# A change to a kernel

A Trainium2 kernel in raw Bass. Each change is traced through the code before it is run; then its result is given, and at the end why.

## The inputs

From the reference program:

~~~python
kernel_name = 'mk_vit_tower_d2_tok_img768_r4_bd6747'
~~~

The reference program's inputs, by name, type and shape:

~~~text
x: float32 [16, 3, 96, 96]
L0_tok_ln_gamma: float32 [3840]
L0_tok_ln_beta: float32 [3840]
L0_tok_W: float32 [192, 3840]
L0_tok_b: float32 [192]
L0_attn_Wqkv: float32 [576, 192]
L0_attn_Wproj: float32 [192, 192]
L0_attn_bproj: float32 [192]
L0_attn_s_q: float32 []
L0_attn_s_k: float32 []
L0_attn_s_v: float32 []
L0_attn_s_attn: float32 []
L0_attn_s_after: float32 []
L0_ffn_router_w: float32 [192, 8]
L0_ffn_router_b: float32 [8]
L0_ffn_w1: float32 [8, 192, 512]
L0_ffn_w2: float32 [8, 192, 512]
L0_ffn_w3: float32 [8, 512, 192]
L1_attn_ln1_w: float32 [192]
L1_attn_ln1_b: float32 [192]
L1_attn_ln2_w: float32 [192]
L1_attn_ln2_b: float32 [192]
L1_attn_in_proj_w: float32 [902, 192]
L1_attn_conv_w: float32 [512, 4]
L1_attn_conv_b: float32 [512]
L1_attn_dt_bias: float32 [6]
L1_attn_A_log: float32 [6]
L1_attn_D_skip: float32 [6]
L1_attn_ssm_norm_w: float32 [384]
L1_attn_out_proj_w: float32 [192, 384]
L1_attn_fc1_w: float32 [768, 192]
L1_attn_fc2_w: float32 [192, 384]
L1_ffn_router_w: float32 [8, 192]
L1_ffn_Wg: float32 [8, 768, 192]
L1_ffn_Wu: float32 [8, 768, 192]
L1_ffn_Wd: float32 [8, 192, 768]
~~~

## The kernel

This version passes the check below. Parts that the changes do not touch are left out, as marked.

~~~python
from contextlib import ExitStack
import numpy as np
import concourse.bass as bass
from concourse import mybir
ALU = mybir.AluOpType
ACT = mybir.ActivationFunctionType
F32 = mybir.dt.float32
BF16 = mybir.dt.bfloat16
I32 = mybir.dt.int32
U32 = mybir.dt.uint32
AX = mybir.AxisListType
P = 128
IMGS, CH, SIDE, PATCH = 16, 3, 96, 16
GRID = SIDE // PATCH
NTOK = GRID * GRID
T = IMGS * NTOK
TT = (T + P - 1) // P
TPAD = TT * P
LAST = T - (TT - 1) * P
D, DH, DM = 192, 96, 2
HB = IMGS // 2 * NTOK
WIN = GRID + 1
NWIN = IMGS * WIN * WIN
NCH = CH * 2 * 4
NALL = NCH + CH * 2
RING = 12
KTOK = PATCH * PATCH * CH * 5
PAIRS = IMGS // 2
HEADS, HD = 12, 16
HH = HEADS // 2
QLO, QHI, AHI = -4.0, 3.0, 7.0
MAGIC = 12582912.0
EPS = 1e-5
E = 8
SSH, SSD, SSN = 6, 64, 64
DI = SSH * SSD
DC = 4
HP = DI // P
SEG = NTOK + DC - 1
M1_TILES = (T + E * (P - 1)) // P
M2_TILES = (2 * T + E * (P - 1)) // P
M1_H, M2_H = 512, 768
WARM_START, WARM_SCORES, WARM_SORTED, WARM_NORM = 20, 6, 9, 12
TILE_BANK = (4, 5, 6, 7, 1)
SUMS = 8
N_CONST = 28
W2 = 2 * HH * NTOK
SEGW = SSH * NTOK
def token_sums(eng, first, src, row, tot, step):
    w = src.rearrange("p y (r x) -> p (y r) x", x=WIN)
    step(eng.tensor_tensor(row.rearrange("p y r x -> p (y r) x"), w[:, :, 0:GRID], w[:, :, 1:WIN], ALU.add))
    r = row.rearrange("p y (b r) x -> p y b (r x)", r=WIN)
    t = tot[:, 0:T].rearrange("p (b n) -> p b n", n=NTOK)
    step(eng.tensor_tensor(t, r[:, 0, :, 0:NTOK], r[:, 0, :, GRID:GRID + NTOK], ALU.add))
    step(eng.tensor_tensor(t, t, r[:, 1, :, 0:NTOK], ALU.add))
    step(eng.tensor_tensor(t, t, r[:, 1, :, GRID:GRID + NTOK], ALU.add))
    for wy in range(2):
        for xh in range(2):
            half = slice(64 * xh, 64 * xh + 64)
            c = src[half, 1 - wy].rearrange("p (b r x) -> p b r x", r=WIN, x=WIN)
            c = c[:, :, wy:wy + GRID, 1 - xh:1 - xh + GRID]
            th = tot[half, 0:T].rearrange("p (b r x) -> p b r x", r=GRID, x=GRID)
            step(eng.tensor_tensor(th, th, c, ALU.add))
def build(nc, A, out):
    with ExitStack() as ctx:
        def sb(name, shape, dt=F32, scope=ctx):
            return scope.enter_context(nc.sbuf_tensor(name, shape, dt))
        ps = ctx.enter_context(nc.psum_tensor("ps", [P, 8, 512], F32))
        def row_of(b, n, parts=P):
            return ps[0:parts, b:b + n, :].rearrange("p b n -> p (b n)")
        def two_halves(b, parts=P):
            return ps[0:parts, b:b + 2, 0:HB]
        def scratch(name, n, dt):
            return nc.dram_tensor(name, (n * P, D), dt, kind="Internal").ap()
        sorted_x = [scratch("sorted_x0", M1_TILES, F32), scratch("sorted_x1", M2_TILES, F32)]
        sorted_y = [scratch("sorted_y0", M1_TILES, BF16), scratch("sorted_y1", M2_TILES, F32)]
        ident = sb("ident", [P, P])
        identb = sb("identb", [P, P], BF16)
        ones = sb("ones", [P, P])
        onesb = sb("onesb", [P, P], BF16)
        earlier = sb("earlier", [P, P], BF16)
# ... lines 82 to 87 left out
        inv_k = sb("inv_k", [P, 1])
        eps_t = sb("eps_t", [P, 1])
        magic_t = sb("magic_t", [P, 1])
        neg_magic = sb("neg_magic", [P, 1])
        zeros = sb("zeros", [P, D])
        ones8 = sb("ones8", [P, E])
        busy = sb("busy", [P, 512], BF16)
        wqkv = sb("wqkv", [DH, DM, 3 * D])
# ... lines 96 to 113 left out
        arena = ExitStack()
# ... lines 115 to 117 left out
        w3 = [sb(f"w3_{i}", [P, M2_H // P, D]) for i in range(2)]
        h = sb("h", [P, TT, D])
        hb = sb("hb", [P, TT, D])
        xn = sb("xn", [P, TT, D])
        xt = sb("xt", [DH, DM, TPAD])
        xtp = sb("xtp", [DH, DM, IMGS, 64])
        st6 = sb("st6", [P, TT, 6])
# ... lines 125 to 142 left out
        pick = sb("pick", [P, 2, TT, E])
        slotf = sb("slotf", [P, 2, TT])
        slot = sb("slot", [P, 2, TT], I32)
        teb = sb("teb", [1, M2_TILES, E])
        tef = sb("tef", [1, M2_TILES])
        te = sb("te", [1, M2_TILES], I32)
        gsum = sb("gsum", [P, TT])
        gate = sb("gate", [P, 2, TT])
        arena = ExitStack()
# ... lines 152 to 160 left out
        tot = sb("tot", [P, 2, TPAD], scope=arena)
# ... lines 162 to 169 left out
        arena = ExitStack()
# ... lines 171 to 178 left out
        pre = sb("pre", [P, 2, W2], scope=arena)
# ... lines 180 to 184 left out
        rsc = sb("rsc", [P, 5], scope=arena)
        c_sc = sb("c_sc", [P, 4], scope=arena)
        arena.close()
        arena = ExitStack()
        xg = sb("xg", [P, M2_TILES, D], scope=arena)
        xgt = sb("xgt", [DH, DM, M2_TILES * P], scope=arena)
        sg = sb("sg", [P, 2, M2_H // 2], scope=arena)
        ht = sb("ht", [P, 2, M2_H // 2], scope=arena)
        ysb = [sb("ysb0", [P, 2, D], BF16, scope=arena), sb("ysb1", [P, 2, D], scope=arena)]
        yg = [sb("yg0", [P, 1, TT, D], BF16, scope=arena), sb("yg1", [P, 2, TT, D], scope=arena)]
        arena.close()
        arena = ExitStack()
# ... lines 197 to 217 left out
        S = {n: ctx.enter_context(nc.semaphore(n)) for n in """
            d_gam d_x0 d_x1 d_x2 d_w0 d_w1 d_w2 d_wu d_att d_ssm d_zero1 d_zero2 d_out
            d_scat1 d_scat2 d_xg0 d_xg1 d_xg2 d_xg3 d_w12a d_w12b d_w3a d_w3b d_ya d_yb d_yg
            g_const g_pad g_sq a_beta g_wout g_hb g_ssm
            v_c v_rs v_top a_cv a_dtr a_ssr v_wug v_weff v_st v_acc v_h v_bn v_mv v_xn v_xt v_qe v_ki v_vi v_pre v_clip v_oi v_ot
            v_var v_v2 v_lg v_oh v_slot v_te v_gt v_ht v_cv v_u v_one v_la g_av v_gm v_mix v_dtx v_ys v_yz
            v_x2 v_fc v_cs
            a_sq a_xp a_s12 a_std a_xt a_qf a_vf a_at a_of a_ot a_ex a_gt a_sg a_y a_cp a_z a_xs a_dt
            a_dec a_ysq a_fc
# ... lines 227 to 230 left out
        d_y = (S["d_ya"], S["d_yb"])
        MOE = (dict(n=M1_TILES, hid=M1_H, k=1, w12=A["m1_w12"], w3=A["m1_w3"], before=0),
               dict(n=M2_TILES, hid=M2_H, k=2, w12=A["m2_w12"], w3=A["m2_w3"], before=M1_TILES))
        N_ATT, N_SSM, N_FIRST = 16 * 7, 16 * 13, 10
        block = ctx.enter_context(nc.Block())
        @block.sync
        def _(sp):
            def load(dst, src, s):
                sp.dma_start(dst, src).then_inc(S[s], 16)
            load(gam[:], A["gam"], "d_gam")
            load(bet[:], A["bet"], "d_gam")
            load(wall[:, NCH:NALL, :], A["w_un"], "d_wu")
            for c in range(CH):
                load(wall[:, 8 * c:8 * c + 8, :], A["w_sh"][:, 8 * c:8 * c + 8, :], f"d_w{c}")
                load(xw[:, c], A["xw"][:, c], f"d_x{c}")
            for dst, name in ((wqkv, "wqkv"), (wproj, "wproj"), (bproj, "bproj"), (scales, "scales"),
                              (tok_b, "tok_b"), (rw[0], "rw1"), (rb1, "rb1")):
                load(dst[:], A[name], "d_att")
            for dst, name in ((rw[1], "rw2"), (inproj, "inproj"), (convw, "convw"), (convb, "convb"),
                              (dskip, "dskip"), (dtb, "dtb"), (alog, "alog"), (normw, "normw"),
                              (outproj, "outproj"), (fc1, "fc1"), (fc2, "fc2"), (ln1, "ln1"), (ln2, "ln2")):
                load(dst[:], A[name], "d_ssm")
            sp.wait_ge(S["g_const"], 1)
            for m in range(2):
                load(sorted_x[m].rearrange("(n p) d -> p n d", p=P),
                     zeros[:].unsqueeze(1).broadcast_to([P, MOE[m]["n"], D]), f"d_zero{m + 1}")
            def experts_io(m):
                r = MOE[m]
                n, hid, before = r["n"], r["hid"], r["before"]
                def expert(j):
                    return sp.value_load(te[0:1, bass.ds(j, 1)], min_val=0, max_val=E - 1)
                def up_weights(e, b):
                    sp.dma_start(w12[b][:, :, 0:2 * hid],
                                 r["w12"][bass.ds(e, 1)].rearrange("e p m n -> (e p) m n")).then_inc(d_w12[b], 16)
                def down_weights(e, b):
                    sp.dma_start(w3[b][:, 0:hid // P, :],
                                 r["w3"][bass.ds(e, 1)].rearrange("e p c n -> (e p) c n")).then_inc(d_w3[b], 16)
                sp.wait_ge(S["v_te"], m + 1)
                for b in range(2):
                    e = expert(b)
                    up_weights(e, b)
                    down_weights(e, b)
                sp.wait_ge(S[f"d_scat{m + 1}"], 16 * TT * r["k"])
                q = n // 4
                for i in range(4):
                    load(xg[:, q * i:q * i + q, :],
                         sorted_x[m].rearrange("(n p) d -> p n d", p=P)[:, q * i:q * i + q, :], f"d_xg{i}")
                with sp.Fori(1, n // 2) as i:
                    for b in range(2):
                        e = expert(i * 2 + b)
                        sp.wait_ge(S["p_gu"], i * 4 + (2 * b - 2 + 2 * before))
                        up_weights(e, b)
                        sp.wait_ge(S["p_y"], i * 2 + (b - 1 + before))
                        down_weights(e, b)
            experts_io(0)
            experts_io(1)
            for t in range(TT):
                rows = P if t < TT - 1 else LAST
                sp.wait_ge(S["v_h"], 4 * TT + 2 * t + 2)
                load(out[t * P:t * P + rows, :], h[0:rows, t, :], "d_out")
            sp.wait_ge(S["d_out"], 16 * TT)
        @block.gpsimd
        def _(pool):
            g = nc.gpsimd
            made = [0]
            def const(ins):
                made[0] += 1
                ins.then_inc(S["g_const"], 1)
                pool.wait_ge(S["g_const"], made[0])
            const(g.memset(zeros[:], 0.0))
            const(g.memset(ones[:], 1.0))
            const(g.memset(inv_k[:], 1.0 / KTOK))
            const(g.memset(eps_t[:], EPS))
# ... lines 304 to 310 left out
            assert made[0] == N_FIRST
            g.memset(xt[:, :, T:TPAD], 0.0).then_inc(S["g_pad"], 1)
            g.memset(xtp[:, :, :, NTOK:64], 0.0).then_inc(S["g_pad"], 1)
            n_sq = [0]
            def step(ins):
                n_sq[0] += 1
                ins.then_inc(S["g_sq"], 1)
                pool.wait_ge(S["g_sq"], n_sq[0])
            pool.wait_ge(S["a_sq"], 2)
            step(g.tensor_tensor(xsq[:, 0], xsq[:, 0], xsq[:, 1], ALU.add))
            pool.wait_ge(S["a_sq"], 3)
            step(g.tensor_tensor(xsq[:, 0], xsq[:, 0], xsq[:, 2], ALU.add))
            token_sums(g, 0, xsq[:, 0], row[:, 1], tot[:, 1], step)
# ... lines 324 to 347 left out
                         allow_small_or_imprecise_dtypes=True))
            const(g.iota(iota_t[:], pattern=[[1, M2_TILES], [0, E]], base=0, channel_multiplier=0,
                         allow_small_or_imprecise_dtypes=True))
            assert made[0] == N_CONST
            pool.wait_ge(S["v_h"], TT)
            g.memset(ki[:, :, :, NTOK:64], 0.0).then_inc(S["g_pad"], 1)
            g.memset(vi[:], 0.0).then_inc(S["g_pad"], 1)
            g.memset(at[:, :, W2:512], 0.0).then_inc(S["g_pad"], 1)
            g.memset(ot[:, :, T:TPAD], 0.0).then_inc(S["g_pad"], 1)
            pool.wait_ge(S["d_att"], N_ATT)
            g.tensor_tensor(hb[:], h[:], bproj[:].unsqueeze(1).broadcast_to([P, TT, D]), ALU.add)\
                .then_inc(S["g_hb"], 1)
            pool.wait_ge(S["d_ssm"], N_SSM)
            g.tensor_tensor(outproj[:], outproj[:], normw[:].unsqueeze(2).broadcast_to([P, HP, D]), ALU.mult)\
                .then_inc(S["g_wout"], 1)
            def experts_io(m):
                r = MOE[m]
                n, before = r["n"], r["before"]
                pool.wait_ge(S["v_slot"], m + 1)
                pool.wait_ge(S["v_xn"], TT * (2 if m == 0 else 6))
                pool.wait_ge(S[f"d_zero{m + 1}"], 16)
                for k in range(r["k"]):
                    for t in range(TT):
                        rows = P if t < TT - 1 else LAST
                        g.indirect_dma_start(
                            sorted_x[m], bass.IndirectOffsetOnAxis(ap=slot[0:rows, k, t:t + 1], axis=0),
                            xn[0:rows, t, :], None).then_inc(S[f"d_scat{m + 1}"], 16)
                with pool.Fori(0, n // 2) as i:
                    for b in range(2):
                        pool.wait_ge(S["a_y"], i * 2 + (b + 1 + before))
                        dst = sorted_y[m].rearrange("(n p) d -> n p d", p=P)[bass.ds(i * 2 + b, 1)]
                        g.dma_start(dst.rearrange("n p d -> (n p) d"), ysb[m][:, b, :]).then_inc(d_y[b], 16)
                for b in range(2):
                    pool.wait_ge(d_y[b], 8 * (n + before))
                for t in range(TT):
                    for k in range(r["k"]):
                        rows = P if t < TT - 1 else LAST
                        g.indirect_dma_start(
                            yg[m][0:rows, k, t, :], None, sorted_y[m],
                            bass.IndirectOffsetOnAxis(ap=slot[0:rows, k, t:t + 1], axis=0))\
                            .then_inc(S["d_yg"], 16)
            experts_io(0)
            pool.wait_ge(S["v_h"], 3 * TT)
            g.memset(xpad[:, :, :, 0:DC - 1], 0.0).then_inc(S["g_ssm"], 1)
            g.memset(xst[:, :, :, NTOK:64], 0.0).then_inc(S["g_ssm"], 1)
            g.memset(bt[:, :, NTOK:64], 0.0).then_inc(S["g_ssm"], 1)
            g.memset(yt[:, :, T:TPAD], 0.0).then_inc(S["g_ssm"], 1)
            g.memset(dtr[:, :, NTOK:64], 0.0).then_inc(S["g_ssm"], 1)
            g.memset(ssr[:, T:TPAD], 0.0).then_inc(S["g_ssm"], 1)
            pool.wait_ge(S["v_la"], 1)
            g.tensor_tensor(av[:].rearrange("p j h n -> p (j h) n"),
                            dtw[:, 1].rearrange("p j h -> p (j h)").unsqueeze(2)
                            .broadcast_to([P, PAIRS * SSH, NTOK]),
                            upto[:].unsqueeze(1).broadcast_to([P, PAIRS * SSH, NTOK]), ALU.mult)\
                .then_inc(S["g_av"], 1)
            pool.wait_ge(S["v_x2"], TT)
            g.tensor_tensor(hb[:], h[:], x2[:], ALU.add).then_inc(S["g_hb"], 1)
            experts_io(1)
        @block.scalar
        def _(act):
# ... lines 408 to 434 left out
            def deviations(i):
                for t in range(TT):
                    act.wait_ge(S["v_mv"], TT * (i - 1) + t + 1)
                    a.activation(std[:, t:t + 1], mv[:, t, 1:2], ACT.Sqrt, bias=eps_t[:])\
                        .then_inc(S["a_std"], 1)
            def transposed(i, padded=False, ln=None):
                act.wait_ge(S["p_tr"], 2 * i - 1)
                act.wait_ge(S["g_pad"], 2)
                src = row_of(0, 2, DH)[:, 0:T]
                dst = xt[:, 0, 0:T]
                if padded:
                    src = src.rearrange("p (b n) -> p b n", n=NTOK)
                    dst = xtp[:, 0, :, 0:NTOK]
                if ln is None:
                    a.copy(dst, src).then_inc(S["a_xt"], 1)
                else:
                    act.wait_ge(S["d_ssm"], N_SSM)
                    a.activation(dst, src, ACT.Identity, bias=ln[:, 1, 0:1],
                                 scale=ln[:, 0, 0:1]).then_inc(S["a_xt"], 1)
# ... lines 454 to 456 left out
            for r in range(4):
# ... lines 458 to 462 left out
                a.activation(qf[:, r, :].rearrange("p (b n) -> p b n", b=2), two_halves(4 + 2 * (r % 2), DH),
                             ACT.Identity,
                             bias=magic_t[0:DH, :], scale=rsc[0:DH, r // 2:r // 2 + 1]).then_inc(S["a_qf"], 1)
            act.wait_ge(S["g_pad"], 6)
            for j in range(PAIRS):
# ... lines 468 to 472 left out
            for q in range(4):
                act.wait_ge(S["p_av"], 2 * q + 2)
                a.activation(of[:, 2 * q:2 * q + 2, :].rearrange("p j d -> p (j d)"), ps[:, q, 0:2 * D],
                             ACT.Identity, bias=magic_t[:], scale=c_sc[:, 1:2]).then_inc(S["a_of"], 1)
            act.wait_ge(S["p_otr"], 1)
            a.copy(ot[:, 0, 0:T].rearrange("p (b n) -> p b n", n=NTOK),
                   ps[0:DH, 4, :].bitcast(BF16).rearrange("p (b n) -> p b n", n=64)[:, :, 0:NTOK])\
                .then_inc(S["a_ot"], 1)
            def experts(m):
                r = MOE[m]
                n, half, before = r["n"], r["hid"] // 2, r["before"]
                deviations(2 if m == 0 else 5)
                transposed(2 if m == 0 else 5)
                act.wait_ge(S["v_lg"], m + 1)
                s = slice(0, E) if m == 0 else slice(0, 1)
                a.activation(ex8[:, :, s], below[:, :, s], ACT.Exp).then_inc(S["a_ex"], 1)
                q = n // 4
# ... lines 490 to 493 left out
                def silu(j, s):
                    act.wait_ge(S["p_gu"], j * 2 + (s + 1 + 2 * before))
                    a.activation(sg[:, s, 0:half], ps[:, 2 * s, 0:half], ACT.Silu).then_inc(S["a_sg"], 1)
                def result(j, b, stored=None):
                    act.wait_ge(S["p_y"], j + (1 + before))
                    if stored is not None:
                        act.wait_ge(d_y[b], stored * 16 + 8 * before)
                    a.copy(ysb[m][:, b, :], ps[:, 4 + b, 0:D]).then_inc(S["a_y"], 1)
                silu(0, 0)
                silu(0, 1)
# ... lines 504 to 574 left out
        def _(dve):
            v = nc.vector
            chain = [0]
            def link(ins):
                chain[0] += 1
                ins.then_inc(S["v_c"], 1)
                dve.wait_ge(S["v_c"], chain[0])
# ... lines 582 to 598 left out
            def step(ins):
                n_st[0] += 1
                ins.then_inc(S["v_st"], 1)
                dve.wait_ge(S["v_st"], n_st[0])
# ... lines 603 to 626 left out
            v.tensor_scalar(var[:], var[:], 0.0, None, ALU.max).then_inc(S["v_var"], 1)
# ... lines 628 to 630 left out
            def embedded(t):
                dve.wait_ge(S["p_ht"], t + 1)
                link(v.scalar_tensor_tensor(out=h[:, t, :], in0=s12[:, 0, :], scalar=negmu[:, t:t + 1],
                                            in1=ps[:, TILE_BANK[t], 0:D], op0=ALU.mult, op1=ALU.add))
                v.scalar_tensor_tensor(out=h[:, t, :], in0=h[:, t, :], scalar=prstd[:, t:t + 1],
                                       in1=s12[:, 1, :], op0=ALU.mult, op1=ALU.add).then_inc(S["v_h"], 1)
            def statistics(i, t, src, between=None):
                v.bn_stats(st6[:, t, :], src[:, t, :]).then_inc(S["v_bn"], 1)
                if between is not None:
                    between()
                dve.wait_ge(S["v_bn"], TT * (i - 1) + t + 1)
                v.bn_aggr(mv[:, t, :], st6[:, t, :]).then_inc(S["v_mv"], 1)
            def layer_norm(i, tile, src, ready, base, stds):
                n_r = TT * (i - 1 if i < 3 else i - 2)
                def reciprocal(t):
                    dve.wait_ge(S["a_std"], stds + t + 1)
                    v.reciprocal(rstd[:, t:t + 1], std[:, t:t + 1]).then_inc(S["v_rs"], 1)
                def normalised(t):
                    dve.wait_ge(S["v_rs"], n_r + t + 1)
                    v.tensor_scalar(xn[:, t, :], src[:, t, :], mv[:, t, 0:1], rstd[:, t:t + 1],
                                    ALU.subtract, ALU.mult).then_inc(S["v_xn"], 1)
# ... lines 652 to 659 left out
            def transposed(i, padded=False, ln=None):
                dve.wait_ge(S["p_tr"], 2 * i)
                dve.wait_ge(S["g_pad"], 2)
                src = row_of(2, 2, DH)[:, 0:T]
                dst = xt[:, 1, 0:T]
                if padded:
                    src = src.rearrange("p (b n) -> p b n", n=NTOK)
                    dst = xtp[:, 1, :, 0:NTOK]
                if ln is None:
                    v.tensor_copy(dst, src).then_inc(S["v_xt"], 1)
                else:
                    dve.wait_ge(S["d_ssm"], N_SSM)
                    v.tensor_scalar(dst, src, ln[:, 0, 1:2], ln[:, 1, 1:2], ALU.mult, ALU.add)\
                        .then_inc(S["v_xt"], 1)
# ... lines 674 to 692 left out
            for i in range(2):
                r = slice(64 * i, 64 * i + 64)
                v.tensor_scalar(vi[r, i], vc[r], QHI, None, ALU.min).then_inc(S["v_vi"], 1)
            dve.wait_ge(S["g_pad"], 6)
            for m in range(DM):
                dve.wait_ge(S["a_qf"], m + 3)
                link(v.tensor_scalar(kc[:, m, :], qf[:, 2 + m, :], MAGIC, QLO, ALU.subtract, ALU.max))
                v.tensor_scalar(ki[:, m, :, 0:NTOK], kc[:, m, :].rearrange("p (b n) -> p b n", n=NTOK),
                                QHI, None, ALU.min).then_inc(S["v_ki"], 1)
            dve.wait_ge(S["v_cs"], 3)
            for j in range(PAIRS):
                dve.wait_ge(S["p_sc"], j + 1)
                if j >= 2:
                    dve.wait_ge(S["a_at"], j - 1)
                v.tensor_scalar(pre[:, j % 2, :], ps[:, 4 + j % 4, 0:W2], c_sc[:, 0:1], rsc[:, 3:4],
                                ALU.mult, ALU.mult).then_inc(S["v_pre"], 1)
                dve.wait_ge(S["v_pre"], j + 1)
                v.tensor_scalar(pre[:, j % 2, :], pre[:, j % 2, :], AHI, MAGIC, ALU.min, ALU.add)\
                    .then_inc(S["v_clip"], 1)
            for q in range(4):
                dve.wait_ge(S["a_of"], q + 1)
                j2 = slice(2 * q, 2 * q + 2)
                link(v.tensor_scalar(oc[:, j2], of[:, j2], MAGIC, QLO, ALU.subtract, ALU.max))
                v.tensor_scalar(oi[:, j2], oc[:, j2], QHI, None, ALU.min).then_inc(S["v_oi"], 1)
            dve.wait_ge(S["p_otr"], 2)
            v.tensor_copy(ot[:, 1, 0:T].rearrange("p (b n) -> p b n", n=NTOK),
# ... lines 719 to 721 left out
            def attended(t):
                dve.wait_ge(S["p_proj"], t + 1)
                v.scalar_tensor_tensor(out=h[:, t, :], in0=ps[:, TILE_BANK[t], 0:D], scalar=scales[:, 4:5],
                                       in1=hb[:, t, :], op0=ALU.mult, op1=ALU.add).then_inc(S["v_h"], 1)
            def experts(m, tile):
                r = MOE[m]
                n, half, before, K = r["n"], r["hid"] // 2, r["before"], r["k"]
                i_ln = 2 if m == 0 else 5
                layer_norm(i_ln, tile, h, "v_h", TT * (1 if m == 0 else 3),
                           TT + 1 if m == 0 else 3 * TT + 4)
# ... lines 732 to 749 left out
                    v.tensor_copy(ohb[:], oh[:, 0]).then_inc(S["v_oh"], 1)
# ... lines 751 to 753 left out
                    v.tensor_tensor(ohb[:], oh[:, 0], oh[:, 1], ALU.add).then_inc(S["v_oh"], 1)
# ... lines 755 to 763 left out
                link(v.tensor_reduce(tef[:, 0:n], teb[:, 0:n, :], AX.X, ALU.add))
                v.tensor_scalar(te[:, 0:n], tef[:, 0:n], float(E - 1), None, ALU.min).then_inc(S["v_te"], 1)
                link(v.tensor_tensor(base_e[:], cum_e[:], tiles_e[:], ALU.subtract))
                link(v.tensor_scalar(base_e[:], base_e[:], float(P), None, ALU.mult))
                link(v.tensor_tensor(rank_b[:], ps[:, 7, 0:TT * E].rearrange("p (t e) -> p t e", e=E),
                                     base_e[:].unsqueeze(1).broadcast_to([P, TT, E]), ALU.add))
                for k in range(K):
                    link(v.tensor_tensor(pick[:, k], rank_b[:], oh[:, k], ALU.mult))
                    link(v.tensor_reduce(slotf[:, k], pick[:, k], AX.X, ALU.add))
                v.tensor_copy(slot[:, 0:K], slotf[:, 0:K]).then_inc(S["v_slot"], 1)
                dve.wait_ge(S["a_ex"], m + 1)
                if K == 1:
# ... lines 776 to 782 left out
                for i in range(4):
                    dve.wait_ge(S["p_gt"], 8 * m + 2 * i + 2)
                    v.tensor_copy(xgt[:, 1, q * i * P:q * (i + 1) * P], ps[0:DH, 5 + 2 * (i % 2), 0:q * P])\
                        .then_inc(S["v_gt"], 1)
                def product(j, s):
                    dve.wait_ge(S["a_sg"], j * 2 + (s + 1 + 2 * before))
                    v.tensor_tensor(ht[:, s, 0:half], sg[:, s, 0:half], ps[:, 2 * s + 1, 0:half], ALU.mult)\
                        .then_inc(S["v_ht"], 1)
                with dve.Fori(0, n // 2) as i:
                    for b in range(2):
                        for s in range(2):
                            product(i * 2 + b, s)
                for t in range(TT):
                    rows = P if t < TT - 1 else LAST
                    dve.wait_ge(S["d_yg"], 16 * (TT * (1 if m else 0) + TT * K))
                    for k in range(K):
                        v.scalar_tensor_tensor(out=h[0:rows, t, :], in0=yg[m][0:rows, k, t, :],
                                               scalar=gate[0:rows, k, t:t + 1], in1=h[0:rows, t, :],
                                               op0=ALU.mult, op1=ALU.add).then_inc(S["v_h"], 1)
                        if K == 2 and k == 0:
                            dve.wait_ge(S["v_h"], 4 * TT + 2 * t + 1)
                    if m == 0:
                        dve.wait_ge(S["v_h"], 2 * TT + t + 1)
                        statistics(3, t, h)
            experts(0, attended)
            dve.wait_ge(S["a_std"], 2 * TT + 2)
            link(v.reciprocal(rstd[:], std[:]))
            link(v.tensor_tensor(var2[:], mv[:, :, 1], rstd[:], ALU.mult))
            v.tensor_tensor(var2[:], var2[:], rstd[:], ALU.mult).then_inc(S["v_v2"], 1)
            dve.wait_ge(S["a_std"], 2 * TT + 3)
            link(v.reciprocal(rstd2[:], std2[:]))
            link(v.tensor_tensor(rstd2[:], rstd2[:], rstd[:], ALU.mult))
            for dst, r in ((xn2, rstd2), (xn, rstd)):
                for t in range(TT):
                    v.tensor_scalar(dst[:, t, :], h[:, t, :], mv[:, t, 0:1], r[:, t:t + 1],
                                    ALU.subtract, ALU.mult).then_inc(S["v_xn"], 1)
            transposed(3, padded=True, ln=ln1)
            v.tensor_scalar(nega[:, 2], alog[:], 88.7, None, ALU.min).then_inc(S["v_u"], 1)
# ... lines 821 to 828 left out
            v.tensor_scalar(dtw[:, 3], dtw[:, 2], 1.0, None, ALU.add).then_inc(S["v_one"], 1)
# ... lines 830 to 846 left out
            v.tensor_scalar(dtw[:, 1], dtw[:, 1], 200.0, -1.0, ALU.min, ALU.mult).then_inc(S["v_la"], 1)
# ... lines 848 to 883 left out
                v.tensor_tensor(yt[:, r, 0:T], yt[:, r, 0:T], zs[:, r, :], ALU.mult).then_inc(S["v_yz"], 1)
            dve.wait_ge(S["a_std"], 2 * TT + 4)
            link(v.reciprocal(rstd2[:], std2[:]))
            def scanned(t):
                dve.wait_ge(S["p_out"], t + 1)
                v.scalar_tensor_tensor(out=x2[:, t, :], in0=ps[:, TILE_BANK[t], 0:D],
                                       scalar=rstd2[:, t:t + 1], in1=xn[:, t, :], op0=ALU.mult, op1=ALU.add)\
                    .then_inc(S["v_x2"], 1)
# ... lines 892 to 899 left out
            def fed_forward(t):
                dve.wait_ge(S["p_f2"], t + 1)
                v.tensor_tensor(h[:, t, :], ps[:, TILE_BANK[t], 0:D], hb[:, t, :], ALU.add)\
                    .then_inc(S["v_h"], 1)
            experts(1, fed_forward)
        @block.tensor
        def _(pe):
            mm = nc.tensor.matmul
            def keep_busy(bank, n):
                for _ in range(n):
                    mm(ps[:, bank, :], busy[:, 0:P], busy[:], start=True, stop=True)
            pe.wait_ge(S["g_const"], N_FIRST)
            keep_busy(0, WARM_START)
            def chunk(n, t):
                return mm(ps[:, TILE_BANK[t], 0:D], xp[:, n % RING, t * P:t * P + P], weff[:, n, :],
                          start=(n == 0), stop=(n == NCH - 1))
# ... lines 916 to 919 left out
                for t in range(TT):
                    ins = chunk(n, t)
                ins.then_inc(S["p_ch"], 1)
            pe.wait_ge(S["v_st"], SUMS + 2)
            pe.wait_ge(S["g_sq"], SUMS + 2)
            for t in range(TT):
                for s in range(2):
                    ins = mm(ps[:, 2, 2 * t + s:2 * t + s + 1], tot[:, s, t * P:t * P + P], inv_k[:],
                             start=True, stop=True)
            ins.then_inc(S["p_st"], 1)
            pe.wait_ge(S["v_weff"], 3 * CH)
            pe.wait_ge(S["a_xp"], NCH)
            for t in range(TT):
                for n in range(NCH - 8, NCH):
                    ins = chunk(n, t)
                ins.then_inc(S["p_ht"], 1)
                if t == 1:
                    for s in range(2):
                        pe.wait_ge(S["v_acc"], 1 if s == 0 else 5)
                        mm(ps[:, 3, s * D:s * D + D], ones[:], acc[:, s, :], start=True, stop=True)\
                            .then_inc(S["p_st"], 1)
            def transposes(i, src, count):
                for t in range(TT):
                    pe.wait_ge(S["v_xn"], count + t + 1)
                    for m in range(DM):
                        ins = nc.tensor.transpose(row_of(2 * m, 2, DH)[:, t * P:t * P + P],
                                                  src[:, t, m * DH:m * DH + DH], ident[:])
                        if t == TT - 1:
                            ins.then_inc(S["p_tr"], 1)
                    keep_busy(TILE_BANK[t % 4], 2)
                pe.wait_ge(S["a_xt"], i)
                pe.wait_ge(S["v_xt"], i)
            def windows(m, b):
                return xtp[:, m, 8 * b:8 * b + 8, 0:NTOK]
            transposes(1, xn, 0)
            pe.wait_ge(S["d_att"], N_ATT)
            for r in range(4):
                if r == 2:
# ... lines 958 to 970 left out
            def scores(j):
                if j == 0:
                    pe.wait_ge(S["a_vf"], 1)
                    keep_busy(0, WARM_SCORES)
                    pe.wait_ge(S["v_qe"], 2 * HH)
                    pe.wait_ge(S["v_ki"], 2)
                    pe.wait_ge(S["a_qf"], 4)
                if j >= 4:
                    pe.wait_ge(S["v_pre"], j - 3)
                for i in range(2):
                    for m in range(DM):
                        ins = mm(ps[64 * i:64 * i + 64, 4 + j % 4, m * HH * NTOK:(m + 1) * HH * NTOK],
                                 ki[:, m, 2 * j + i, :],
                                 qe[:, m, 2 * j + i].rearrange("p h n -> p (h n)"), start=True, stop=True)
                ins.then_inc(S["p_sc"], 1)
            def attend(j):
                if j == 0:
                    pe.wait_ge(S["v_vi"], 2)
                pe.wait_ge(S["a_at"], j + 1)
                for i in range(2):
                    for hh in range(HEADS):
                        ins = mm(ps[64 * i:64 * i + 64, j // 2, (j % 2) * D + hh * HD:(j % 2) * D + (hh + 1) * HD],
                                 at[:, j % 2, hh * NTOK:hh * NTOK + 64], vi[:, i, j, hh * HD:(hh + 1) * HD],
                                 start=True, stop=True)
                ins.then_inc(S["p_av"], 1)
            for j in range(PAIRS + 4):
                if j >= 4:
                    attend(j - 4)
                if j < PAIRS:
                    scores(j)
            for m in range(DM):
# ... lines 1002 to 1048 left out
                def up(j, b, s, wait=True):
                    if s == 0:
                        pe.wait_ge(d_w12[b], (j + (2 - b)) * 8 + 8 * before)
                    if wait:
                        pe.wait_ge(S["v_ht"], j * 2 + (s - 1 + 2 * before))
                    for g in range(2):
                        for c in range(tiles):
                            col = g * hid + (s * tiles + c) * P
                            for m in range(DM):
                                ins = mm(ps[:, 2 * s + g, c * P:c * P + P], w12[b][:, m, col:col + P],
                                         xgt[:, m, bass.ds(j * P, P)], start=(m == 0), stop=(m == 1))
                    ins.then_inc(S["p_gu"], 1)
                def down(j, b, s, wait=True):
                    pe.wait_ge(S["v_ht"], j * 2 + (s + 1 + 2 * before))
                    if s == 0:
                        pe.wait_ge(d_w3[b], (j + (2 - b)) * 8 + 8 * before)
                    if s == 0 and wait:
                        pe.wait_ge(S["a_y"], j + (before - 1))
                    for c in range(tiles):
                        ins = mm(ps[:, 4 + b, 0:D], ht[:, s, c * P:c * P + P], w3[b][:, s * tiles + c, :],
                                 start=(s == 0 and c == 0), stop=(s == 1 and c == tiles - 1))
                    if s == 1:
                        ins.then_inc(S["p_y"], 1)
# ... lines 1072 to 1133 left out
            def token_major(j):
                if j == 1:
                    pe.wait_ge(S["v_gm"], 1)
                if j >= 2:
                    pe.wait_ge(S["v_dtx"], j - 1)
                for r in range(HP):
                    ins = nc.tensor.transpose(ps[:, 6 + j % 2, r * P:r * P + P],
                                              xst[:, r, 2 * j:2 * j + 2, :].rearrange("p i n -> p (i n)"),
                                              ident[:])
                ins.then_inc(S["p_xs"], 1)
# ... lines 1144 to 1200 left out
def _halves(w):
    return w.reshape(DM, DH, -1).transpose(1, 0, 2)
def _chunks(w):
    return w.reshape(-1, P, w.shape[-1]).transpose(1, 0, 2)
def _patch_rows(w):
    n = w.shape[0]
    w = w.reshape(n, 2, 8, 2, 8, 5, CH)
    sh = np.stack([w[..., s, :] for s in (1, 3, 4, 2)])
    sh = sh.transpose(4, 3, 5, 6, 2, 0, 1)
    sh = sh.reshape(P, NCH, n)
    un = w[..., 0, :]
    un = un[:, ::-1, :, ::-1]
    un = un.transpose(3, 2, 4, 5, 1, 0).reshape(P, CH * 2, n)
    return sh, un
def _rows(w):
    return np.broadcast_to(w.reshape(1, -1), (P, w.size))
def kernel(**inputs):
# ... lines 1218 to 1241 left out
    L = "L1_attn_"
# ... lines 1243 to 1256 left out
    for name, arr in a.items():
        arrays["in_" + name] = np.ascontiguousarray(arr)
        aps[name] = nc.dram_tensor("in_" + name, arr.shape, mybir.dt.from_np(arr.dtype),
                                   kind="ExternalInput").ap()
    out = nc.dram_tensor("out_h", (T, D), F32, kind="ExternalOutput").ap()
# ... lines 1262 to 1265 left out
~~~

## The check

Each version is built for the chip and then run in the instruction-level simulator with its race detector on. The run must end, and the outputs must be finite and agree with the reference within bounds. A version can fail by a data race, a semaphore race, a deadlock, NaN or inf, wrong values, a read of memory that it has not written, or a refusal by the build. The simulator fills memory that was never written with NaN and refuses most reads of bytes that still belong to an earlier tile.

## Change 1, to the kernel above

~~~diff
--- before.py
+++ after.py
@@ -40,10 +40,10 @@
 M1_TILES = (T + E * (P - 1)) // P
 M2_TILES = (2 * T + E * (P - 1)) // P
 M1_H, M2_H = 512, 768
-WARM_START, WARM_SCORES, WARM_SORTED, WARM_NORM = 20, 6, 9, 12
+WARM_START, WARM_SCORES, WARM_SORTED, WARM_NORM = 20, 12, 9, 12
 TILE_BANK = (4, 5, 6, 7, 1)
 SUMS = 8
-N_CONST = 28
+N_CONST = 31
 W2 = 2 * HH * NTOK
 SEGW = SSH * NTOK
 def token_sums(eng, first, src, row, tot, step):
@@ -70,10 +70,12 @@
             return ps[0:parts, b:b + n, :].rearrange("p b n -> p (b n)")
         def two_halves(b, parts=P):
             return ps[0:parts, b:b + 2, 0:HB]
-        def scratch(name, n, dt):
-            return nc.dram_tensor(name, (n * P, D), dt, kind="Internal").ap()
-        sorted_x = [scratch("sorted_x0", M1_TILES, F32), scratch("sorted_x1", M2_TILES, F32)]
-        sorted_y = [scratch("sorted_y0", M1_TILES, BF16), scratch("sorted_y1", M2_TILES, F32)]
+        def scratch(name, rows, cols, dt):
+            return nc.dram_tensor(name, (rows, cols), dt, kind="Internal").ap()
+        sorted_x = [scratch("sorted_x0", M1_TILES * P, D + 1, F32),
+                    scratch("sorted_x1", M2_TILES * P, D + 1, F32)]
+        token_y = [scratch("token_y0", TPAD + P, D, BF16),
+                   scratch("token_y1", 2 * TPAD + P, D, F32)]
         ident = sb("ident", [P, P])
         identb = sb("identb", [P, P], BF16)
         ones = sb("ones", [P, P])
@@ -89,7 +91,7 @@
         eps_t = sb("eps_t", [P, 1])
         magic_t = sb("magic_t", [P, 1])
         neg_magic = sb("neg_magic", [P, 1])
-        zeros = sb("zeros", [P, D])
+        blank = sb("blank", [P, 2, D + 1])
         ones8 = sb("ones8", [P, E])
         busy = sb("busy", [P, 512], BF16)
         wqkv = sb("wqkv", [DH, DM, 3 * D])
@@ -118,7 +120,8 @@
         w3 = [sb(f"w3_{i}", [P, M2_H // P, D]) for i in range(2)]
         h = sb("h", [P, TT, D])
         hb = sb("hb", [P, TT, D])
-        xn = sb("xn", [P, TT, D])
+        xn_row = sb("xn_row", [P, TT, D + 1])
+        xn = xn_row[:, :, 0:D]
         xt = sb("xt", [DH, DM, TPAD])
         xtp = sb("xtp", [DH, DM, IMGS, 64])
         st6 = sb("st6", [P, TT, 6])
@@ -186,7 +189,10 @@
         c_sc = sb("c_sc", [P, 4], scope=arena)
         arena.close()
         arena = ExitStack()
-        xg = sb("xg", [P, M2_TILES, D], scope=arena)
+        xn_row2 = sb("xn_row2", [P, TT, D + 1], scope=arena)
+        waited = sb("waited", [1, 1], scope=arena)
+        idt = sb("idt", [P, 2], I32, scope=arena)
+        xg = sb("xg", [P, M2_TILES, D + 1], scope=arena)
         xgt = sb("xgt", [DH, DM, M2_TILES * P], scope=arena)
         sg = sb("sg", [P, 2, M2_H // 2], scope=arena)
         ht = sb("ht", [P, 2, M2_H // 2], scope=arena)
@@ -220,7 +226,7 @@
             d_scat1 d_scat2 d_xg0 d_xg1 d_xg2 d_xg3 d_w12a d_w12b d_w3a d_w3b d_ya d_yb d_yg
             g_const g_pad g_sq a_beta g_wout g_hb g_ssm
             v_c v_rs v_top a_cv a_dtr a_ssr v_wug v_weff v_st v_acc v_h v_bn v_mv v_xn v_xt v_qe v_ki v_vi v_pre v_clip v_oi v_ot
-            v_var v_v2 v_lg v_oh v_slot v_te v_gt v_ht v_cv v_u v_one v_la g_av v_gm v_mix v_dtx v_ys v_yz
+            v_var v_v2 v_lg v_oh v_slot v_te v_gt v_ht v_cv v_u v_one a_xn2 g_id g_idt v_la g_av v_gm v_mix v_dtx v_ys v_yz
             v_x2 v_fc v_cs
             a_sq a_xp a_s12 a_std a_xt a_qf a_vf a_at a_of a_ot a_ex a_gt a_sg a_y a_cp a_z a_xs a_dt
             a_dec a_ysq a_fc
@@ -231,7 +237,7 @@
         d_y = (S["d_ya"], S["d_yb"])
         MOE = (dict(n=M1_TILES, hid=M1_H, k=1, w12=A["m1_w12"], w3=A["m1_w3"], before=0),
                dict(n=M2_TILES, hid=M2_H, k=2, w12=A["m2_w12"], w3=A["m2_w3"], before=M1_TILES))
-        N_ATT, N_SSM, N_FIRST = 16 * 7, 16 * 13, 10
+        N_ATT, N_SSM, N_FIRST = 16 * 7, 16 * 13, 13
         block = ctx.enter_context(nc.Block())
         @block.sync
         def _(sp):
@@ -250,10 +256,10 @@
                               (dskip, "dskip"), (dtb, "dtb"), (alog, "alog"), (normw, "normw"),
                               (outproj, "outproj"), (fc1, "fc1"), (fc2, "fc2"), (ln1, "ln1"), (ln2, "ln2")):
                 load(dst[:], A[name], "d_ssm")
-            sp.wait_ge(S["g_const"], 1)
+            sp.wait_ge(S["g_const"], 3)
             for m in range(2):
                 load(sorted_x[m].rearrange("(n p) d -> p n d", p=P),
-                     zeros[:].unsqueeze(1).broadcast_to([P, MOE[m]["n"], D]), f"d_zero{m + 1}")
+                     blank[:, m:m + 1, :].broadcast_to([P, MOE[m]["n"], D + 1]), f"d_zero{m + 1}")
             def experts_io(m):
                 r = MOE[m]
                 n, hid, before = r["n"], r["hid"], r["before"]
@@ -282,6 +288,12 @@
                         up_weights(e, b)
                         sp.wait_ge(S["p_y"], i * 2 + (b - 1 + before))
                         down_weights(e, b)
+                for b in range(2):
+                    sp.wait_ge(d_y[b], 8 * (n + before))
+                for k in range(r["k"]):
+                    y = token_y[m][k * TPAD:(k + 1) * TPAD, :].rearrange("(t p) d -> p t d", p=P)
+                    load(yg[m][:, k, 0:TT - 1, :], y[:, 0:TT - 1], "d_yg")
+                    load(yg[m][0:LAST, k, TT - 1, :], y[0:LAST, TT - 1], "d_yg")
             experts_io(0)
             experts_io(1)
             for t in range(TT):
@@ -297,7 +309,12 @@
                 made[0] += 1
                 ins.then_inc(S["g_const"], 1)
                 pool.wait_ge(S["g_const"], made[0])
-            const(g.memset(zeros[:], 0.0))
+            const(g.memset(blank[:], 0.0))
+            for m in range(2):
+                const(g.iota(blank[:, m, D:D + 1].bitcast(I32), pattern=[[0, 1]], base=(m + 1) * TPAD,
+                             channel_multiplier=1))
+            const(g.iota(xn_row[:, :, D:D + 1].bitcast(I32), pattern=[[P, TT], [0, 1]], base=0,
+                         channel_multiplier=1))
             const(g.memset(ones[:], 1.0))
             const(g.memset(inv_k[:], 1.0 / KTOK))
             const(g.memset(eps_t[:], EPS))
@@ -363,29 +380,34 @@
             def experts_io(m):
                 r = MOE[m]
                 n, before = r["n"], r["before"]
+                if m == 1:
+                    pool.wait_ge(S["v_h"], 4 * TT)
+                    g.iota(xn_row2[:, :, D:D + 1].bitcast(I32), pattern=[[P, TT], [0, 1]], base=TPAD,
+                           channel_multiplier=1).then_inc(S["g_id"], 1)
                 pool.wait_ge(S["v_slot"], m + 1)
                 pool.wait_ge(S["v_xn"], TT * (2 if m == 0 else 6))
                 pool.wait_ge(S[f"d_zero{m + 1}"], 16)
-                for k in range(r["k"]):
+                for k, rows_of in enumerate((xn_row, xn_row2)[0:r["k"]]):
+                    if k == 1:
+                        pool.wait_ge(S["a_xn2"], 1)
+                        pool.wait_ge(S["g_id"], 1)
                     for t in range(TT):
                         rows = P if t < TT - 1 else LAST
                         g.indirect_dma_start(
                             sorted_x[m], bass.IndirectOffsetOnAxis(ap=slot[0:rows, k, t:t + 1], axis=0),
-                            xn[0:rows, t, :], None).then_inc(S[f"d_scat{m + 1}"], 16)
+                            rows_of[0:rows, t, :], None).then_inc(S[f"d_scat{m + 1}"], 16)
+                pool.wait_ge(S["d_xg3"], 16 * (m + 1))
                 with pool.Fori(0, n // 2) as i:
                     for b in range(2):
-                        pool.wait_ge(S["a_y"], i * 2 + (b + 1 + before))
-                        dst = sorted_y[m].rearrange("(n p) d -> n p d", p=P)[bass.ds(i * 2 + b, 1)]
-                        g.dma_start(dst.rearrange("n p d -> (n p) d"), ysb[m][:, b, :]).then_inc(d_y[b], 16)
-                for b in range(2):
-                    pool.wait_ge(d_y[b], 8 * (n + before))
-                for t in range(TT):
-                    for k in range(r["k"]):
-                        rows = P if t < TT - 1 else LAST
+                        j = i * 2 + b
+                        pool.wait_ge(S["a_y"], j + (1 + before))
+                        g.tensor_copy(idt[:, b:b + 1], xg[:, bass.ds(j, 1), D].bitcast(I32))\
+                            .then_inc(S["g_idt"], 1)
+                        pool.wait_ge(S["g_idt"], j + (1 + before))
+                        g.memset(waited[:], 0.0)
                         g.indirect_dma_start(
-                            yg[m][0:rows, k, t, :], None, sorted_y[m],
-                            bass.IndirectOffsetOnAxis(ap=slot[0:rows, k, t:t + 1], axis=0))\
-                            .then_inc(S["d_yg"], 16)
+                            token_y[m], bass.IndirectOffsetOnAxis(ap=idt[:, b:b + 1], axis=0),
+                            ysb[m][:, b, :], None).then_inc(d_y[b], 16)
             experts_io(0)
             pool.wait_ge(S["v_h"], 3 * TT)
             g.memset(xpad[:, :, :, 0:DC - 1], 0.0).then_inc(S["g_ssm"], 1)
@@ -483,6 +505,9 @@
                 n, half, before = r["n"], r["hid"] // 2, r["before"]
                 deviations(2 if m == 0 else 5)
                 transposed(2 if m == 0 else 5)
+                if m == 1:
+                    act.wait_ge(S["v_xn"], 6 * TT)
+                    a.copy(xn_row2[:, :, 0:D], xn[:]).then_inc(S["a_xn2"], 1)
                 act.wait_ge(S["v_lg"], m + 1)
                 s = slice(0, E) if m == 0 else slice(0, 1)
                 a.activation(ex8[:, :, s], below[:, :, s], ACT.Exp).then_inc(S["a_ex"], 1)
@@ -704,7 +729,7 @@
                 dve.wait_ge(S["p_sc"], j + 1)
                 if j >= 2:
                     dve.wait_ge(S["a_at"], j - 1)
-                v.tensor_scalar(pre[:, j % 2, :], ps[:, 4 + j % 4, 0:W2], c_sc[:, 0:1], rsc[:, 3:4],
+                v.tensor_scalar(pre[:, j % 2, :], ps[:, 4 + j % 3, 0:W2], c_sc[:, 0:1], rsc[:, 3:4],
                                 ALU.mult, ALU.mult).then_inc(S["v_pre"], 1)
                 dve.wait_ge(S["v_pre"], j + 1)
                 v.tensor_scalar(pre[:, j % 2, :], pre[:, j % 2, :], AHI, MAGIC, ALU.min, ALU.add)\
@@ -794,7 +819,7 @@
                             product(i * 2 + b, s)
                 for t in range(TT):
                     rows = P if t < TT - 1 else LAST
-                    dve.wait_ge(S["d_yg"], 16 * (TT * (1 if m else 0) + TT * K))
+                    dve.wait_ge(S["d_yg"], 16 * (2 if m == 0 else 6))
                     for k in range(K):
                         v.scalar_tensor_tensor(out=h[0:rows, t, :], in0=yg[m][0:rows, k, t, :],
                                                scalar=gate[0:rows, k, t:t + 1], in1=h[0:rows, t, :],
@@ -920,13 +945,6 @@
                 for t in range(TT):
                     ins = chunk(n, t)
                 ins.then_inc(S["p_ch"], 1)
-            pe.wait_ge(S["v_st"], SUMS + 2)
-            pe.wait_ge(S["g_sq"], SUMS + 2)
-            for t in range(TT):
-                for s in range(2):
-                    ins = mm(ps[:, 2, 2 * t + s:2 * t + s + 1], tot[:, s, t * P:t * P + P], inv_k[:],
-                             start=True, stop=True)
-            ins.then_inc(S["p_st"], 1)
             pe.wait_ge(S["v_weff"], 3 * CH)
             pe.wait_ge(S["a_xp"], NCH)
             for t in range(TT):
@@ -934,6 +952,13 @@
                     ins = chunk(n, t)
                 ins.then_inc(S["p_ht"], 1)
                 if t == 1:
+                    pe.wait_ge(S["v_st"], SUMS + 2)
+                    pe.wait_ge(S["g_sq"], SUMS + 2)
+                    for u in range(TT):
+                        for s in range(2):
+                            ins = mm(ps[:, 2, 2 * u + s:2 * u + s + 1], tot[:, s, u * P:u * P + P], inv_k[:],
+                                     start=True, stop=True)
+                    ins.then_inc(S["p_st"], 1)
                     for s in range(2):
                         pe.wait_ge(S["v_acc"], 1 if s == 0 else 5)
                         mm(ps[:, 3, s * D:s * D + D], ones[:], acc[:, s, :], start=True, stop=True)\
@@ -975,11 +1000,11 @@
                     pe.wait_ge(S["v_qe"], 2 * HH)
                     pe.wait_ge(S["v_ki"], 2)
                     pe.wait_ge(S["a_qf"], 4)
-                if j >= 4:
-                    pe.wait_ge(S["v_pre"], j - 3)
+                if j >= 3:
+                    pe.wait_ge(S["v_pre"], j - 2)
                 for i in range(2):
                     for m in range(DM):
-                        ins = mm(ps[64 * i:64 * i + 64, 4 + j % 4, m * HH * NTOK:(m + 1) * HH * NTOK],
+                        ins = mm(ps[64 * i:64 * i + 64, 4 + j % 3, m * HH * NTOK:(m + 1) * HH * NTOK],
                                  ki[:, m, 2 * j + i, :],
                                  qe[:, m, 2 * j + i].rearrange("p h n -> p (h n)"), start=True, stop=True)
                 ins.then_inc(S["p_sc"], 1)
@@ -993,9 +1018,10 @@
                                  at[:, j % 2, hh * NTOK:hh * NTOK + 64], vi[:, i, j, hh * HD:(hh + 1) * HD],
                                  start=True, stop=True)
                 ins.then_inc(S["p_av"], 1)
-            for j in range(PAIRS + 4):
-                if j >= 4:
-                    attend(j - 4)
+            for j in range(PAIRS + 3):
+                if j >= 3:
+                    keep_busy(7, 5 if j == 3 else 1)
+                    attend(j - 3)
                 if j < PAIRS:
                     scores(j)
             for m in range(DM):
~~~

### Trace

1. Hunks in order.
- `WARM_SCORES` 6→12; `N_CONST` 28→31.
- `sorted_x` rows widen to 193; `sorted_y` becomes `token_y` (768 and 1408 rows).
- `zeros` becomes `blank` [P,2,193]; `xn` becomes a view of `xn_row`.
- Expert arena: new `xn_row2`, `waited`, `idt`; `xg` is 193 wide.
- New semaphores `a_xn2`, `g_id`, `g_idt`; `N_FIRST` 13.
- SP: `g_const` ≥ 3, fill from `blank`; new `d_y` waits and `yg` loads.
- Pool: three iotas; second row set, `d_xg3` wait, `idt` copy, memset of `waited`, scatter to `token_y`.
- ACT: copy into `xn_row2`.
- DVE: score banks `4 + j % 3`; `d_yg` counts.
- PE: `p_st` block moved; three score banks; `keep_busy(7, …)`.

2. Counts. T=576, TT=5, TPAD=640, LAST=64. M1_TILES=1592//128=12, M2_TILES=2168//128=16. One const becomes four: 10+3=13 and 28+3=31. `g_const` ≥ 3 covers the memset and both `blank` iotas. Pad ids run 640..767 (m=0) and 1280..1407 (m=1), inside `token_y`. Real ids are 0..575 and 640..1215. Each tile's ids are unique, since a pad row carries its own partition number. No index is out of bounds.

3. `d_yg`. SP issues 2 loads for m=0 (32) and 4 for m=1 (96 in total). DVE waits for 32 and 96, the full counts. SP waits `d_y[b]` ≥ 96, then ≥ 8·28=224. That equals 6, then 14, scatters per b, all that can have been issued. The loads read rows 0..575 of each block, which the scatters write if every token holds a slot. These waits close.

4. Does the `idt` rewrite race the earlier scatter that reads `idt[:, b]`? For j=2, Pool waits `a_y` ≥ 3. `result` has `act.wait_ge(d_y[b], stored * 16 + 8 * before)` before the copy that increments `a_y`. So the scatter of j−2 is complete, provided `stored` is passed as the `ysb` reuse already requires; the calls are left out. The scatter follows `pool.wait_ge(S["g_idt"], j + (1 + before))`, with counts 1..12 and then 13..28. Closed by those two waits.

5. Does the copy from `xg[:, j, D]` follow its load? The loads use `d_xg0..3`, one per quarter. The only direct wait on Pool is `d_xg3` ≥ 16(m+1). The Trainium skill, "DMA: Bandwidth & Descriptors", states that completion is not FIFO per issuing engine, so this wait alone is not relied on for the other quarters. The chain for the other quarters is `a_y` ← `p_y` ← `v_ht` ← `a_sg` ← `p_gu`, and `up` reads `xgt`, which ACT and DVE copy from PE's transposes of `xg`. The `d_xg` waits on PE are left out. Tile j's result needs tile j's load, so the read is ordered through `a_y`. The m=1 reload of `xg` follows SP's `d_y` waits, which follow all m=0 copies.

6. `g.memset(waited[:], 0.0)` has no `then_inc`, and no wait names it.
- Against itself: each trip has the `g_idt` wait on a later copy on the same partition 0, hence the same core. The repeated write is plausibly ordered.
- Against other arenas: the arenas are opened and closed one after another, so `waited`, just past the 5·193·4=3860 B of `xn_row2` in the expert arena, overlaps attention and scan tensors.
- Attention data is dead by then, through `v_slot`.
- After the last m=0 trip (j=11) the memset is followed by the scatter. The scatter's `d_y` leads to `d_yg`, `v_h` and the scan phase.
- Does the DMA's completion prove that the memset has finished? The Trainium skill, "GPSIMD Engine Reference", states that a core starts the next instruction only after it finishes its own share, and that cores 0–1 build the descriptors. Partition 0 belongs to core 0, so the memset's issue precedes the descriptors. No semaphore carries its completion directly.
- Pool later increments `g_ssm` from memsets issued after it. Which scan tensor covers that place, and who writes it first, is left out.
This stays a possible race that the printed lines do not settle.

7. `xn_row2`. The iota waits `v_h` ≥ 20. That count is reached after `fed_forward`: embedded 5, attended 10, m=0 combine 15, fed_forward 20. It follows `p_f2`, so the scan arena is spent. The ACT copy waits `v_xn` ≥ 30, and writes columns 0..191 while the iota writes column 192, so the bytes are disjoint. The k=1 scatter waits for `a_xn2` and `g_id`. All 128 partitions of `xn` are written by `normalised`. The id column of `xn_row` lies outside the arenas and is never rewritten. Ids travel as small integer bit patterns through same-dtype DMAs and an I32 copy; values below 2^24 stay exact. Closed by the waits named.

8. Moved `p_st` block. PE now increments `p_ht` to 1 and 2, then waits `v_st` ≥ 10 and `g_sq` ≥ 10. The DVE sums and Pool's `token_sums` come before `embedded`, and the printed lines show no wait of theirs on `p_ht` or `p_st`. The `p_st` order is unchanged: stats 1, then bank 3 gives 2 and 3. `embedded(0)` needs `negmu` and `s12`, which come from `p_st`; PE reaches those without needing `v_h`. `p_st` ≥ 1 is now reached later, which only strengthens its waiters. Banks 2 and 3 are outside `TILE_BANK`, so `start=True` clears no open group's bits. Does the new `a_xp` ≥ 24 or `v_weff` wait ahead of the block depend on `p_st`? The ACT and DVE lines are left out. No cycle is visible in the printed lines.

9. Score ring, PE order: s0, s1, s2, busy, a0, s3, … a4, s7, a5, a6, a7.
- s3 writes bank 4 after `v_pre` ≥ 1, which is DVE's read for j=0. s7 (bank 5) waits `v_pre` ≥ 5, which is j=4 (bank 5). The banks match.
- a0 needs `a_at` ≥ 1, which needs only `p_sc` ≥ 1.
- `at` has two slots, so ACT's j=2 write needs a0. a0 now comes earlier and does not depend on it.
- `attend` writes banks 0–3.
No deadlock arises here.

10. `keep_busy(7, 5)` at j=3: are earlier readers of bank 7 finished? ACT reads `two_halves(4 + 2 * (r % 2))`, which is banks 6–7 for r=1 and 3. `scores(0)` waits `a_qf` ≥ 4 and `a_vf` ≥ 1 beforehand. The old scores(3) wrote bank 7 with only the waits of `scores(0)`, so they cover the readers. No DVE read of bank 7 remains in the loop. The last busy matmul precedes a7; the Trainium skill, "PSUM — Partial Sum Buffer", states that matmuls complete in program order, so later bank 7 readers that wait on a PE semaphore are ordered. The longer `keep_busy(0, 12)` sits behind the same `a_vf` wait.

11. Legality and space. Pool touches SBUF only. The scatter uses the same dtype on both sides (BF16 for m=0, F32 for m=1). All new addresses are 4-byte aligned. Growth is about 4 KiB in one arena plus 0.8 KiB for `blank`; the total cannot be formed. Any use of `zeros` in left-out lines cannot be checked.

12. Weighing. No printed line gives a certain fault. The open risks, in rank: a race on `waited` or `idt` against scan tensors; a build refusal of the register-indexed copy or the iota views; an unseen cycle around `p_st`. The riskiest new access is the scatter reading `idt`, closed by `pool.wait_ge(S["g_idt"], j + (1 + before))` and, for the rewrite, by the `a_y` wait. The forecast is a pass, with a race as the likeliest alternative.

Verdict before the run: it passes the check (chance of passing: 62 in 100).

### Result

The version failed with a data race.

~~~text
RaceCondition: Single-core race (core 0)
WRITE(token_y0) without proper synchronization with prior op WRITE(token_y0) that updates d_ya to 16, but this WRITE only waited on d_ya >= 0. Both are SDMA packets (numbered per (queue, engine) ring, over the whole run, in the order their producers registered them): prior is packet #5 on SWDGE queue 0 (qPoolDynamic) engine 6; current is packet #6 on SWDGE queue 0 (qPoolDynamic) engine 6: same ring (engine 6), but no packet from #5 up to (not including) #6 carries DMB or WB, and a bit on the later packet itself orders nothing before it. Remedy: DMB or WB on the earlier packet (or one between t [cut]
Prior Instruction I-470 :  PL DMACopy out=[dt.bfloat16@token_y0_set:[[192, 768], [1, 192]]] in=[dt.bfloat16@ysb0_set:[[384, 128], [1, 192]], dt.int32@idt_set:[[2, 128], [1, 1]], R[Pool_last_index_468]] queue=qPoolDynamic mode=Copy oob_is_err=True cce_op=AluOpType.bypass single_packet=False ant_dge_precooked=False  update:S[d_ya]+=16
Current Instruction I-487 :  PL DMACopy out=[dt.bfloat16@token_y0_set:[[192, 768], [1, 192]]] in=[dt.bfloat16@ysb0_set+192:[[384, 128], [1, 192]], dt.int32@idt_set+1:[[2, 128], [1, 1]], R[Pool_last_index_485]] queue=qPoolDynamic mode=Copy oob_is_err=True cce_op=AluOpType.bypass single_packet=False ant_dge_precooked=False  update:S[d_yb]+=16
~~~

## Trying a fix

The message sets I-470, the b=0 scatter that raises `d_ya` to 16, against I-487, the b=1 scatter that updates `d_yb` and waited only for `d_ya` >= 0. Both write `token_y0`; the text is cut inside its remedy. The change fills every pad row of `sorted_x` with an id from `blank`, which is `(m + 1) * TPAD` plus the partition, the same in every tile. For m=0, 12·128 − 576 = 960 pad rows share ids 640..767. Ids are unique within one tile but repeat across tiles, and the same ring orders no two writes. The `a_y` and `g_idt` waits order compute only. A repair can finish each scatter before the next. Waiting on the other slot's semaphore does this in both loops; distinct ids would need more rows and id columns.

~~~diff
--- before.py
+++ after.py
@@ -405,4 +405,5 @@
                             .then_inc(S["g_idt"], 1)
                         pool.wait_ge(S["g_idt"], j + (1 + before))
+                        pool.wait_ge(d_y[1 - b], (j + b) * 8 + 8 * before)
                         g.memset(waited[:], 0.0)
                         g.indirect_dma_start(
~~~

For b=1 the wait is `d_ya` >= 16(i+1) + 8·before, and for b=0 it is `d_yb` >= 16i + 8·before: exactly the preceding scatter. For m=1 the base is 96, already reached. Each awaited scatter was issued earlier by Pool, so no cycle arises, and later increments follow the wait. What remains is a fault hidden behind this one: the unsignalled memset of `waited` against scan tensors, or another unseen overlap. A pass is likelier. Chance of passing: 77 in 100.

The patched version passed the check.

The run confirms that finishing each scatter before the next removes the reported race; it was not run on a chip. The pad ids still repeat; the patch orders the writes that share them, and gives up having two `token_y` scatters in flight. Pad ids distinct per tile would be another cure. The cause's "order compute only" is likely false from j=2 on: `a_y` follows `act.wait_ge(d_y[b], stored * 16 + 8 * before)`, so it likely covers scatter j−2 (the calls are left out).

## Why change 1 failed

The rule is in the message and in "DMA: Bandwidth & Descriptors", the page that step 5 uses: being on one engine and queue does not order a write by a later DMA after an earlier DMA's write, and here Pool had no wait on the earlier one's completion semaphore. Before the change each tile wrote its own `sorted_y` slab through `bass.ds(i * 2 + b, 1)`, so no order was needed.

By the code, SP loads only rows 0..575 of each `TPAD` block, so the contested rows are never read and likely only the checker objects (not run on a chip).

The trace in hindsight. Step 2 had the numbers and closed too early: "Each tile's ids are unique, since a pad row carries its own partition number." It tested uniqueness within one DMA only; the fill by `broadcast_to` repeats the ids in the next tile.

Step 4 found that `a_y` orders scatter j after j−2, provided `stored` is passed as needed, but applied this only to `idt`. It never asked what orders scatter 1 after scatter 0 on `token_y`. Step 12 accordingly named the read of `idt` as the riskiest access. Its "No printed line gives a certain fault" was false: the `blank` fill and the scatter loop, both printed, give one. For m=0 the 960 pad rows make 160 on average for each pair of tiles b=0 and b=1, and there are only 128 pad ids, so in some pair both scatters write the same row.

Step 6 credits "GPSIMD Engine Reference" with cores 0–1 building descriptors; that page speaks of a pair of Q7 cores. Its suspected race on `waited` is not the reported one. The patched version keeps that memset and passed, so the check found no race there.

To carry over. When per-tile stores to disjoint slabs become indirect scatters into one shared tensor, check that destination indices, pad and discard rows included, are unique across all scatters that no completion wait separates, not only within each DMA.
